# A change to a kernel

A Trainium2 kernel in Tile for eight cores. Each change is traced through the code before it is run; then its result is given, and at the end why.

## The inputs

From the reference program:

~~~python
kernel_name = 'mk_adaln_d1_jaxref_r4_270ce2'
~~~

The reference program's inputs, by name, type and shape, before any split over the cores:

~~~text
L0_attn_x: bfloat16 [16, 512, 256]
L0_attn_Wq: bfloat16 [256, 256]
L0_attn_bq: bfloat16 [256]
L0_attn_Wk: bfloat16 [256, 256]
L0_attn_bk: bfloat16 [256]
L0_attn_Wv: bfloat16 [256, 256]
L0_attn_bv: bfloat16 [256]
L0_attn_Wpos: bfloat16 [256, 256]
L0_attn_bpos: bfloat16 [256]
L0_attn_Wo: bfloat16 [256, 256]
L0_attn_bo: bfloat16 [256]
L0_ffn_router_w: bfloat16 [16, 256]
L0_ffn_router_b: bfloat16 [16]
L0_ffn_w1: bfloat16 [1024, 256]
L0_ffn_b1: bfloat16 [1024]
L0_ffn_w2: bfloat16 [256, 1024]
L0_ffn_b2: bfloat16 [256]
L0_c: bfloat16 [16, 256]
L0_wmod: bfloat16 [256, 1536]
~~~

## The kernel

This version passes the check below.

~~~python
from contextlib import ExitStack
import ml_dtypes
import numpy as np
import concourse.tile as tile
from concourse import bass, mybir
from concourse.kernels.custom_comms.operand import get_peer_info
from concourse.libnrt import PhysicalAddress, logical_to_physical_core_id
AF = mybir.ActivationFunctionType
ALU = mybir.AluOpType
BF = mybir.dt.bfloat16
F32 = mybir.dt.float32
AXES = ("core_a", "core_b", "hbm")
B, T, D, H, DH = 2, 512, 256, 16, 16
NF = 55
BIG = 1.0e30
def input_shard_spec():
    return {"L0_attn_x": (AXES, None, None), "L0_c": (AXES, None)}
def _tables():
    w = 1 / 10000.0 ** (2 * np.arange(128) / 256)
    nk = 40
    n = NF - nk
    u = (np.arange(n) + 0.5) / (n - 0.5)
    th = np.concatenate([w[:nk], w[nk] * np.sin(u * np.pi * 0.3) / np.sin(np.pi * 0.3)])
    t = np.arange(T)
    def fit(fn):
        basis, target = fn(np.outer(th, t)), fn(np.outer(w, t))
        a = np.vstack([basis.T, np.eye(NF) * 1e-6])
        r = np.vstack([target.T, np.zeros((NF, 128))])
        sol = np.linalg.lstsq(a, r, rcond=None)[0].T
        assert abs(sol @ basis - target).max() < 1e-6
        return sol
    cc, cs = fit(np.cos), fit(np.sin)
    c, s = np.cos(np.outer(th, t)), np.sin(np.outer(th, t))
    TC = np.zeros((128, T))
    TS = np.zeros((128, T))
    BAS = np.zeros((128, T))
    TC[:NF], TC[NF : 2 * NF], TC[112:] = c, c, 1.0
    TS[:NF], TS[NF : 2 * NF] = s, s
    BAS[:NF], BAS[NF : 2 * NF], BAS[2 * NF] = c, s, 1.0
    CM = np.zeros((256, 2, 128))
    CM[1::2, 0, :NF] = cc
    CM[0::2, 0, NF : 2 * NF] = -cs
    CM[0::2, 1, :NF] = cs
    CM[1::2, 1, NF : 2 * NF] = cc
    IC = np.zeros((128, 2, 128))
    par = np.zeros((128, 2))
    for p in range(128):
        IC[p, 0, 112 + p % 16] = 1.0
        par[p, (p // 16) % 2] = 1.0
    EX = np.zeros((128, 8, 128))
    for i in range(16):
        EX[i, i // 2, 64 * (i % 2) : 64 * (i % 2) + 64] = 1.0
    first = np.concatenate(
        [CM.reshape(2, 128, 256).transpose(1, 0, 2).reshape(128, 512), IC.reshape(128, 256), par], axis=1
    )
    second = np.concatenate([TC, TS, BAS], axis=1)
    cast = lambda a: np.ascontiguousarray(a.astype(ml_dtypes.bfloat16))
    return cast(np.eye(128)), cast(first), cast(second), cast(EX[:16].reshape(16, 1024))
def kernel(tc, ins, outs):
    nc = tc.nc
    PE, V, S, G = nc.tensor, nc.vector, nc.scalar, nc.gpsimd
    out = outs[0]
    x = ins["L0_attn_x"]
    eye, first, second, ex = _tables()
    eye_d = nc.inline_tensor(eye, name="tab_eye")
    first_d = nc.inline_tensor(first, name="tab_first")
    second_d = nc.inline_tensor(second, name="tab_second")
    ex_d = nc.inline_tensor(ex, name="tab_ex")
    with (
        tc.sbuf_pool(name="cst", bufs=1) as cp,
        tc.sbuf_pool(name="wrk", bufs=2) as wp,
        tc.psum_pool(name="ps", bufs=1) as pp,
    ):
        recv = cp.tile([128, 8, 8, 256], BF, name="recv")
        every = cp.tile([128, 8, 16], BF, name="every")
        with ExitStack() as stack, tc.collective(replica_groups=[list(range(8))], shared_outs=[recv[:], every[:]], sems=7) as cc:
            _body(tc, nc, ins, out, x, eye_d, first_d, second_d, ex_d, cp, wp, pp, recv, every, cc, stack)
def _body(tc, nc, ins, out, x, eye_d, first_d, second_d, ex_d, cp, wp, pp, recv, every, cc, stack):
    PE, V, S, G = nc.tensor, nc.vector, nc.scalar, nc.gpsimd
    bc = lambda ap, shape: ap.broadcast_to(shape)
    dp = tc.tile_pool(name="dram", bufs=1, space=bass.MemoryType.DRAM)
    dp = stack.enter_context(dp)
    def work(shape, dt=F32, name="work"):
        return pp.tile(shape, dt, name=name, tag="work", bufs=3)
    S.preload_act_table_set("natural_log_exp_and_others")
    loads_late = []
    def loadw(key, eng, late=False):
        w = ins[key]
        n = w.shape[1]
        t = cp.tile([128, w.shape[0] // 128, n], BF, name=key)
        f = lambda: eng.dma_start(out=t[:], in_=w[:, :].rearrange("(c p) n -> p c n", p=128))
        loads_late.append(f) if late else f()
        return t
    def loadb(key, n, eng, late=False):
        t = cp.tile([128, n], BF, name=key)
        f = lambda: eng.dma_start(out=t[:], in_=ins[key][:].partition_broadcast(128))
        loads_late.append(f) if late else f()
        return t
    c_sb = cp.tile([2, 256], BF, name="c_sb")
    nc.sync.dma_start(out=c_sb[:], in_=ins["L0_c"][:, :])
    xt = [cp.tile([128, 4, 256], BF, name=f"x{b}") for b in range(B)]
    xv = [x[b].rearrange("(t p) d -> p t d", p=128) for b in range(B)]
    for i in (0, 2):
        nc.sync.dma_start(out=xt[0][:, i : i + 2, :], in_=xv[0][:, i : i + 2, :])
    ident_t = cp.tile([128, 128], BF, name="ident")
    nc.sync.dma_start(out=ident_t[:], in_=eye_d[:, :])
    ident = ident_t[:]
    wmod_d = ins["L0_wmod"][:, :].rearrange("(c p) n -> p c n", p=128)
    wmod = cp.tile([128, 2, 1536], BF, name="wmod")
    nc.sync.dma_start(out=wmod[:, :, 0:512], in_=wmod_d[:, :, 0:512])
    wpos = loadw("L0_attn_Wpos", nc.scalar)
    cst1 = cp.tile([128, 770], BF, name="cst1")
    nc.scalar.dma_start(out=cst1[:], in_=first_d[:, :])
    CM = cst1[:, 0:512].rearrange("p (c n) -> p c n", c=2)
    IC = cst1[:, 512:768]
    wk = loadw("L0_attn_Wk", nc.sync)
    wq = loadw("L0_attn_Wq", nc.scalar)
    bqP = cp.tile([128, 2], BF, name="bqP")
    with nc.allow_non_contiguous_dma("256 bias elements"):
        nc.scalar.dma_start(out=bqP[:], in_=ins["L0_attn_bq"][:].rearrange("(c p) -> p c", p=128))
    cst2 = cp.tile([128, 1024], BF, name="cst2")
    nc.sync.dma_start(out=cst2[:], in_=second_d[:, 0:1024])
    TC, TS = cst2[:, 0:512], cst2[:, 512:1024]
    R = cp.tile([128, 16, 512], BF, name="R")
    def basis(q):
        nc.sync.dma_start(
            out=R[0:112, 4 * q : 4 * q + 4, :],
            in_=second_d[0:112, 1024:1536].unsqueeze(1).broadcast_to([112, 4, 512]),
        )
    basis(0)
    wv = loadw("L0_attn_Wv", nc.sync)
    bvB = loadb("L0_attn_bv", 256, nc.sync)
    nc.sync.dma_start(out=xt[1][:], in_=xv[1])
    w1 = loadw("L0_ffn_w1", nc.sync)
    nc.sync.dma_start(out=wmod[:, :, 512:1536], in_=wmod_d[:, :, 512:1536])
    loads_late += [lambda: basis(1), lambda: basis(2)]
    wo = loadw("L0_attn_Wo", nc.sync, late=True)
    boB = loadb("L0_attn_bo", 256, nc.sync, late=True)
    loads_late.append(lambda: basis(3))
    w2 = loadw("L0_ffn_w2", nc.sync, late=True)
    rw = cp.tile([16, 256], BF, name="rw")
    loads_late.append(lambda: nc.sync.dma_start(out=rw[:], in_=ins["L0_ffn_router_w"][:, :]))
    EX = cp.tile([128, 1024], BF, name="EX")
    G.memset(EX[:], 0.0)
    loads_late.append(lambda: nc.sync.dma_start(out=EX[0:16, :], in_=ex_d[:, :]))
    loads_late.append(lambda: nc.sync.dma_start(out=EX[16:17, :], in_=ins["L0_ffn_b1"][:].unsqueeze(0)))
    b2B = loadb("L0_ffn_b2", 256, nc.sync, late=True)
    rbB = loadb("L0_ffn_router_b", 16, nc.sync, late=True)
    eps = cp.tile([128, 1], F32, name="eps")
    V.memset(eps[:], 1e-5)
    WL = cp.tile([128, 2, 2, 256], BF, name="WL")
    WB = cp.tile([128, 2, 256], BF, name="WB")
    parF = cp.tile([128, 2], F32, name="parF")
    def wl_start():
        ps = pp.tile([128, 4, 256], F32, name="S", tag="S", bufs=2)
        for c in range(2):
            for k in range(2):
                PE.matmul(ps[:, c, :], lhsT=wpos[:, k, c * 128 : c * 128 + 128], rhs=CM[:, k, :], start=k == 0, stop=k == 1)
        return ps
    def wl(ps):
        V.tensor_copy(out=parF[:], in_=cst1[:, 768:770])
        for c in range(2):
            V.tensor_tensor(out=WB[:, c, :], in0=ps[:, c, :], in1=IC, op=ALU.add)
        for c in range(2):
            for par in range(2):
                G.tensor_scalar(out=WL[:, par, c, :], in0=WB[:, c, :], scalar1=parF[:, par : par + 1], scalar2=None, op0=ALU.mult)
    class Norm:
        def __init__(self, src, n, dst):
            self.src, self.n, self.dst = src, n, dst
            self.st = wp.tile([128, n, 6], F32, name="st", tag=f"st{n}")
            self.mv = wp.tile([128, n, 2], F32, name="mv", tag=f"mv{n}")
            self.rs = wp.tile([128, n], F32, name="rs", tag=f"rs{n}")
        def stats(self):
            for i in range(self.n):
                V.bn_stats(out=self.st[:, i, :], in_=self.src[:, i, :])
            for i in range(self.n):
                V.bn_aggr(out=self.mv[:, i, :], in_=self.st[:, i, :])
        def rstd(self):
            S.activation(self.rs[:], self.mv[:, :, 1], AF.Ln, bias=eps[:])
            S.activation(self.rs[:], self.rs[:], AF.Exp, scale=-0.5)
        def apply(self):
            for i in range(self.n):
                (G if (self.n, i) == (2, 1) or (self is norm[1] and i == 3) else V).tensor_scalar(
                    out=self.dst[:, i, :], in0=self.src[:, i, :], scalar1=self.mv[:, i, 0:1], scalar2=self.rs[:, i : i + 1],
                    op0=ALU.subtract, op1=ALU.mult,
                )
    modT = cp.tile([128, 4, 2, 2], F32, name="modT")
    def mod_cols(slot, idx):
        ps = work([128, 2, 2, 2])
        for i in range(2):
            for dc in range(2):
                for k in range(2):
                    col = (idx + i) * 256 + dc * 128
                    PE.matmul(ps[:, i, dc, :], lhsT=wmod[:, k, col : col + 128], rhs=cT[:, k, :], start=k == 0, stop=k == 1)
        V.tensor_copy(out=modT[:, slot, :, :], in_=ps[:, 0, :, :])
        V.tensor_scalar(out=modT[:, slot + 1, :, :], in0=ps[:, 1, :, :], scalar1=1.0, scalar2=None, op0=ALU.add)
    zero = cp.tile([128, 512], BF, name="zero")
    V.memset(zero[:], 0.0)
    def warm(n):
        ps = work([128, 512])
        for _ in range(n):
            PE.matmul(ps[:], lhsT=zero[:, 0:128], rhs=zero[:], start=True, stop=True)
    warm(8)
    psc = work([128, 2, 2])
    for k in range(2):
        PE.matmul(psc[:, k, :], lhsT=c_sb[:, k * 128 : k * 128 + 128], rhs=ident[0:2, 0:2], start=True, stop=True)
    cF = cp.tile([128, 2, 2], F32, name="cF")
    th = cp.tile([128, 2, 2], F32, name="th")
    cT = cp.tile([128, 2, 2], BF, name="cT")
    xns = [cp.tile([128, 4, 256], BF, name=f"xn{b}") for b in range(B)]
    norm = [Norm(xt[b], 4, xns[b]) for b in range(B)]
    norm[0].stats()
    V.tensor_copy(out=cF[:], in_=psc[:])
    S.activation(th[:], cF[:], AF.Exp, scale=-1.0)
    norm[0].rstd()
    V.tensor_scalar(out=th[:], in0=th[:], scalar1=1.0, scalar2=None, op0=ALU.add)
    V.reciprocal(out=th[:], in_=th[:])
    V.tensor_tensor(out=cT[:], in0=th[:], in1=cF[:], op=ALU.mult)
    norm[0].apply()
    wl_products = wl_start()
    mod_cols(0, 0)
    warm(3)
    cB = cp.tile([128, 2, 2, 128], BF, name="cB")
    for b in range(B):
        G.tensor_copy(out=cB[:, :, b, :], in_=bc(cT[:, :, b : b + 1], [128, 2, 128]))
    QT = [cp.tile([128, 2, 512], BF, name=f"QT{b}") for b in range(B)]
    KT = [cp.tile([128, 2, 512], BF, name=f"KT{b}") for b in range(B)]
    VT = [cp.tile([128, 4, 16, 17], BF, name=f"VT{b}") for b in range(B)]
    def prep(b):
        xn = xns[b]
        hT = wp.tile([128, 2, 512], BF, name="hT", tag="hT")
        def tr(c):
            ps = work([128, 512], BF)
            for i in range(4):
                PE.transpose(ps[:, i * 128 : i * 128 + 128], xn[:, i, c * 128 : c * 128 + 128], ident)
            sc1, sc2 = modT[:, 1, c, b : b + 1], modT[:, 0, c, b : b + 1]
            if c == 0:
                V.tensor_scalar(out=hT[:, c, :], in0=ps[:], scalar1=sc1, scalar2=sc2, op0=ALU.mult, op1=ALU.add)
            else:
                S.activation(hT[:, c, :], ps[:], AF.Identity, scale=sc1, bias=sc2)
        def kproj(c):
            ps = work([128, 512])
            for k in range(2):
                PE.matmul(ps[:], lhsT=wk[:, k, c * 128 : c * 128 + 128], rhs=hT[:, k, :], start=k == 0, stop=k == 1)
            S.activation(KT[b][:, c, :], ps[:], AF.Copy)
            if b == 1:
                nc.sync.dma_start(out=kds[c][:], in_=KT[b][:, c, :])
                return
            h0 = 8 * c
            if c == 0:
                for h in range(4):
                    nc.sync.dma_start(out=R[112:128, h, :], in_=KT[b][16 * h : 16 * h + 16, c, :])
                h0 = 4
            n = 8 * c + 8 - h0
            kd = dp.tile([n * 16, 512], BF, name="kd", tag=f"kd{c}{b}")
            nc.sync.dma_start(out=kd[:], in_=KT[b][128 - 16 * n : 128, c, :])
            nc.sync.dma_start(out=R[112:128, h0 : h0 + n, :], in_=kd[:].rearrange("(h d) k -> d h k", d=16))
        def qproj(c):
            ps = work([128, 512])
            for k in range(2):
                PE.matmul(ps[:], lhsT=wq[:, k, c * 128 : c * 128 + 128], rhs=hT[:, k, :], start=k == 0, stop=k == 1)
            if b == 0 and c == 0:
                V.tensor_scalar(out=QT[b][:, c, 0:256], in0=ps[:, 0:256], scalar1=bqF[:, c : c + 1], scalar2=None, op0=ALU.add)
                S.activation(QT[b][:, c, 256:512], ps[:, 256:512], AF.Identity, bias=bqF[:, c : c + 1])
            else:
                S.activation(QT[b][:, c, :], ps[:], AF.Identity, bias=bqF[:, c : c + 1])
        def vproj(i):
            ps = work([128, 2, 256])
            for ii in range(2):
                for k in range(2):
                    PE.matmul(ps[:, ii, :], lhsT=hT[:, k, (i + ii) * 128 : (i + ii) * 128 + 128], rhs=wv[:, k, :], start=k == 0, stop=k == 1)
            V.tensor_tensor(
                out=VT[b][:, i : i + 2, :, 0:16], in0=ps[:].rearrange("p t (h d) -> p t h d", d=16),
                in1=bc(bvB[:].rearrange("p (h d) -> p h d", d=16).unsqueeze(1), [128, 2, 16, 16]), op=ALU.add,
            )
        return {
            name + str(i): (lambda f=f, i=i: f(i))
            for name, f in (("tr", tr), ("k", kproj), ("q", qproj), ("v", vproj)) for i in ((0, 2) if name == "v" else (0, 1))
        }
    kds = [dp.tile([128, 512], BF, name=f"kds{c}") for c in range(2)]
    def kload(c):
        nc.sync.dma_start(out=R[112:128, 8 * c : 8 * c + 8, :], in_=kds[c][:].rearrange("(h d) k -> d h k", d=16))
    bqF = cp.tile([128, 2], F32, name="bqF")
    V.tensor_copy(out=bqF[:], in_=bqP[:])
    for b in range(B):
        G.memset(VT[b][:, :, :, 16:17], 1.0)
    mbs = [cp.tile([128, 2, 128], BF, name=f"mb{i}") for i in range(2)]
    mbTs = [cp.tile([128, 256], BF, name=f"mbT{i}") for i in range(2)]
    for i in range(2):
        G.memset(mbs[i][:], 0.0)
        G.memset(mbs[i][:, :, 16:17], 1.0)
        G.memset(mbTs[i][:], 0.0)
    woG = [cp.tile([128, 2, 256], BF, name=f"woG{b}") for b in range(B)]
    w2G = [cp.tile([128, 8, 256], BF, name=f"w2G{b}") for b in range(B)]
    xg = [cp.tile([128, 4, 256], F32, name=f"xg{b}") for b in range(B)]
    b2G = [cp.tile([128, 256], F32, name=f"b2G{b}") for b in range(B)]
    w1T = cp.tile([128, 2, 1024], BF, name="w1T")
    w2T = cp.tile([128, 8, 256], BF, name="w2T")
    rwT = cp.tile([128, 2, 16], BF, name="rwT")
    def gate(b, k, idx):
        g0 = wp.tile([128, 256], F32, name="g0", tag="g0")
        sg = wp.tile([128, 256], F32, name="sg", tag="sg")
        gg = wp.tile([128, 256], BF, name="gg", tag="gg")
        def clamp():
            ps = work([128, 256])
            for kk in range(2):
                PE.matmul(ps[:], lhsT=cB[:, kk, b, :], rhs=wmod[:, kk, idx * 256 : idx * 256 + 256], start=kk == 0, stop=kk == 1)
            V.tensor_scalar(out=sg[:], in0=ps[:], scalar1=0.0, scalar2=0.5, op0=ALU.is_ge, op1=ALU.subtract)
            V.scalar_tensor_tensor(out=g0[:], in0=ps[:], scalar=4.0, in1=sg[:], op0=ALU.mult, op1=ALU.mult)
            V.scalar_tensor_tensor(out=gg[:], in0=g0[:], scalar=0.5, in1=sg[:], op0=ALU.max, op1=ALU.mult)
        if k == 0:
            def scale():
                G.tensor_tensor(out=woG[b][:], in0=wo[:], in1=bc(gg[:].unsqueeze(1), [128, 2, 256]), op=ALU.mult)
                G.tensor_tensor(out=g0[:], in0=gg[:], in1=boB[:], op=ALU.mult)
            def bias(i):
                G.tensor_tensor(out=xg[b][:, i : i + 2, :], in0=xt[b][:, i : i + 2, :], in1=bc(g0[:].unsqueeze(1), [128, 2, 256]), op=ALU.add)
            return [clamp, scale, lambda: bias(0), lambda: bias(2)]
        def scale2(q):
            G.tensor_tensor(
                out=w2G[b][:, 2 * q : 2 * q + 2, :], in0=w2T[:, 2 * q : 2 * q + 2, :],
                in1=bc(gg[:].unsqueeze(1), [128, 2, 256]), op=ALU.mult,
            )
            if q == 0:
                G.tensor_tensor(out=b2G[b][:], in0=gg[:], in1=b2B[:], op=ALU.mult)
        return [clamp] + [lambda q=q: scale2(q) for q in range(4)]
    def t1(c, half):
        ps = work([128, 512], BF)
        for i in range(4):
            PE.transpose(ps[:, i * 128 : i * 128 + 128], w1[:, 4 * half + i, c * 128 : c * 128 + 128], ident)
        V.tensor_copy(out=w1T[:, c, half * 512 : half * 512 + 512], in_=ps[:])
    def t2(q):
        ps = work([128, 2, 256], BF)
        for i in range(2):
            for c in range(2):
                m = 2 * q + i
                PE.transpose(ps[:, i, c * 128 : c * 128 + 128], w2[:, c, m * 128 : m * 128 + 128], ident)
        V.tensor_copy(out=w2T[:, 2 * q : 2 * q + 2, :], in_=ps[:])
    def trw():
        ps = work([128, 2, 16], BF)
        for c in range(2):
            PE.transpose(ps[:, c, :], rw[:, c * 128 : c * 128 + 128], ident[0:16, 0:16])
        V.tensor_copy(out=rwT[:], in_=ps[:])
    Lt, prods = {}, {}
    def lmult(i, s, ps):
        r = 32 * i
        for par in range(2):
            PE.matmul(
                ps[:, par, :], lhsT=WL[r : r + 32, par, 0, 128 * s : 128 * s + 128],
                rhs=QT[0][r : r + 32, 0, 0:256], start=True, stop=True,
            )
    def ltimes(u, q, i, s, ps):
        q0 = 256 * (u % 2)
        t = wp.tile([128, 2, 256], BF, name=f"t{s}", tag=f"t{s}", bufs=3)
        V.tensor_tensor(out=t[:], in0=ps[:], in1=bc((TC, TS)[s][:, q0 : q0 + 256].unsqueeze(1), [128, 2, 256]), op=ALU.mult)
        prods[u, q, i, s] = t
    def ladd(u, q, i, eng):
        if i == 0:
            Lt[u, q] = wp.tile([128, 4, 256], BF, name="L", tag="L", bufs=4)
        eng.tensor_tensor(out=Lt[u, q][:, 2 * i : 2 * i + 2, :], in0=prods[u, q, i, 0][:], in1=prods[u, q, i, 1][:], op=ALU.add)
    def lbuild(u, q, s):
        b, q0, c = u // 2, 256 * (u % 2), q // 2
        pst = [work([128, 2, 256]) for _ in range(2)]
        for par in range(2):
            for i in range(2):
                r = 32 * (2 * (q % 2) + i)
                PE.matmul(
                    pst[i][:, par, :], lhsT=WL[r : r + 32, par, c, 128 * s : 128 * s + 128],
                    rhs=QT[b][r : r + 32, c, q0 : q0 + 256], start=True, stop=True,
                )
        for i in range(2):
            ltimes(u, q, i, s, pst[i])
            if s == 1:
                ladd(u, q, i, G)
    passes = [(0, 0, 2), (0, 2, 2), (1, 0, 2), (1, 2, 1), (1, 3, 1)]
    avs = pp.tile([128, 3, 2, 4, 17], F32, name="av", tag="av", bufs=1)
    Ot, Pt = {}, {}
    rcs = cp.tile([128, 8, 16], F32, name="rcs")
    Y = cp.tile([128, 8, 256], BF, name="Y")
    ones = cp.tile([128, 1], BF, name="ones")
    V.memset(ones[:], 1.0)
    def scores(p, h):
        b, t0, n = passes[p]
        ps = pp.tile([128, 4, n * 128], F32, name="S", tag="S", bufs=2, padded_shape=[128, 4, 256])
        L = Lt[2 * b + t0 // 2, h // 4]
        o = t0 % 2 * 128
        for kt in range(4):
            PE.matmul(ps[:, kt, :], lhsT=R[:, h, kt * 128 : kt * 128 + 128], rhs=L[:, h % 4, o : o + n * 128], start=True, stop=True)
        Pt[p, h] = wp.tile([128, 4, n * 128], BF, name="P", tag=f"P{n}", bufs=4)
        S.activation(Pt[p, h][:], ps[:], AF.Exp, scale=0.25)
    def values(p, h):
        b, t0, n = passes[p]
        P = Pt.pop((p, h))
        av = avs[:, (4 * p + h // 4) % 3]
        for qt in range(n):
            for kt in range(4):
                PE.matmul(
                    av[:, qt, h % 4, :], lhsT=P[:, kt, qt * 128 : qt * 128 + 128], rhs=VT[b][:, kt, h, :],
                    start=kt == 0, stop=kt == 3,
                )
        if h == 0:
            Ot[p] = cp.tile([128, n, 256], BF, name=f"O{p}")
        if h % 4 == 3:
            rc = rcs[:, 4 * b + t0 : 4 * b + t0 + n, h - 3 : h + 1]
            V.reciprocal(out=rc, in_=av[:, 0:n, :, 16])
            V.tensor_tensor(
                out=Ot[p][:, :, (h - 3) * 16 : h * 16 + 16].rearrange("p q (h d) -> p q h d", d=16), in0=av[:, 0:n, :, 0:16],
                in1=bc(rc.unsqueeze(3), [128, n, 4, 16]), op=ALU.mult,
            )
    def post(p):
        b, t0, n = passes[p]
        qts = range(n)
        tile = lambda name, shape, dt, bufs=2: wp.tile(shape, dt, name=name, tag=f"{name}{n}", bufs=bufs)
        OT = tile("OT", [128, 2, n * 128], BF)
        x1 = tile("x1", [128, n, 256], F32)
        x1b = tile("x1b", [128, n, 256], F32)
        xn2 = tile("xn2", [128, n, 256], BF)
        h2T = tile("h2T", [128, 2, n * 128], BF)
        hid = tile("hid", [128, 8, n * 128], BF, 1)
        y = Y[:, 4 * b + t0 : 4 * b + t0 + n, :]
        mb, mbT = mbs[p % 2], mbTs[p % 2]
        nm = Norm(x1, n, xn2)
        def s0():
            ps = work([128, 2, n * 128], BF)
            for c in range(2):
                for qt in qts:
                    PE.transpose(ps[:, c, qt * 128 : qt * 128 + 128], Ot[p][:, qt, c * 128 : c * 128 + 128], ident)
            V.tensor_copy(out=OT[:], in_=ps[:])
        def s1():
            ps = work([128, n, 256])
            for qt in qts:
                for c in range(2):
                    PE.matmul(ps[:, qt, :], lhsT=OT[:, c, qt * 128 : qt * 128 + 128], rhs=woG[b][:, c, :], start=c == 0, stop=c == 1)
            V.tensor_tensor(out=x1[:], in0=ps[:], in1=xg[b][:, t0 : t0 + n, :], op=ALU.add)
            nm.stats()
        def s2():
            nm.rstd()
            nm.apply()
            G.tensor_tensor(out=x1b[:], in0=x1[:], in1=bc(b2G[b][:].unsqueeze(1), [128, n, 256]), op=ALU.add)
        def s3():
            ps = work([128, 2, n * 128], BF)
            for c in range(2):
                for qt in qts:
                    PE.transpose(ps[:, c, qt * 128 : qt * 128 + 128], xn2[:, qt, c * 128 : c * 128 + 128], ident)
            sc1, sc2 = [modT[:, 3, c, b : b + 1] for c in range(2)], [modT[:, 2, c, b : b + 1] for c in range(2)]
            V.tensor_scalar(out=h2T[:, 0, :], in0=ps[:, 0, :], scalar1=sc1[0], scalar2=sc2[0], op0=ALU.mult, op1=ALU.add)
            S.activation(h2T[:, 1, :], ps[:, 1, :], AF.Identity, scale=sc1[1], bias=sc2[1])
        def s4():
            ps = work([128, n, 16])
            for qt in qts:
                for c in range(2):
                    PE.matmul(ps[:, qt, :], lhsT=h2T[:, c, qt * 128 : qt * 128 + 128], rhs=rwT[:, c, :], start=c == 0, stop=c == 1)
            lg = tile("lg", [128, n, 16], F32)
            mx = tile("mx", [128, n, 8], F32)
            mr = tile("mr", [128, n, 16], F32)
            V.tensor_tensor(out=lg[:], in0=ps[:], in1=bc(rbB[:].unsqueeze(1), [128, n, 16]), op=ALU.add)
            for qt in qts:
                V.max(out=mx[:, qt, :], in_=lg[:, qt, :])
            V.memset(mx[:, :, 4:8], -3.0e38)
            for qt in qts:
                V.match_replace(out=mr[:, qt, :], in_to_replace=mx[:, qt, :], in_values=lg[:, qt, :], imm_value=3.0e38)
            V.tensor_scalar(out=mb[:, 0:n, 0:16], in0=mr[:], scalar1=2.9e38, scalar2=-BIG, op0=ALU.is_lt, op1=ALU.mult)
        def s5():
            pm = work([128, n * 128], BF)
            for qt in qts:
                PE.transpose(pm[:, qt * 128 : qt * 128 + 128], mb[:, qt, :], ident)
            V.tensor_copy(out=mbT[0:17, 0 : n * 128], in_=pm[0:17, :])
        def f1(mp):
            ps = work([128, 2, n * 128])
            for i in range(2):
                m = 2 * mp + i
                for c in range(2):
                    PE.matmul(ps[:, i, :], lhsT=w1T[:, c, m * 128 : m * 128 + 128], rhs=h2T[:, c, :], start=c == 0, stop=False)
                PE.matmul(ps[:, i, :], lhsT=EX[:, m * 128 : m * 128 + 128], rhs=mbT[:, 0 : n * 128], start=False, stop=True)
            S.activation(hid[:, 2 * mp : 2 * mp + 2, :], ps[:], AF.Relu)
        fps = {}
        def f2(qt):
            if qt == 0:
                fps[0] = work([128, n, 256])
            ps = fps[0]
            for m in range(8):
                PE.matmul(ps[:, qt, :], lhsT=hid[:, m, qt * 128 : qt * 128 + 128], rhs=w2G[b][:, m, :], start=m == 0, stop=m == 7)
            V.tensor_tensor(out=y[:, qt, :], in0=ps[:, qt, :], in1=x1b[:, qt, :], op=ALU.add)
        return [s0, s1, s2, s3, s4, s5] + [lambda mp=mp: f1(mp) for mp in range(4)] + [lambda qt=qt: f2(qt) for qt in qts]
    fine = cp.tile([128, 8, 16], F32, name="fine")
    mine = cp.tile([128, 16], BF, name="mine")
    least = cp.tile([128, 1], BF, name="least")
    bad = cp.tile([1, 1], mybir.dt.int32, name="bad")
    def compare(slot, n):
        f = fine[:, slot : slot + n, :]
        V.tensor_scalar(out=f, in0=rcs[:, slot : slot + n, :], scalar1=1e20, scalar2=None, op0=ALU.is_lt)
        V.scalar_tensor_tensor(out=f, in0=rcs[:, slot : slot + n, :], scalar=1e-20, in1=f, op0=ALU.is_gt, op1=ALU.mult)
    def tell():
        V.tensor_reduce(out=mine[:], in_=fine[:].rearrange("p t h -> p h t"), op=ALU.min, axis=mybir.AxisListType.X)
        cc.remote_dma_broadcast_einops(every[:], mine[:], remote_sem=cc.sems[5], repeat="R p f -> S p R f")
        cc.wait_inc(cc.sems[5], 16, acquire=[every[:]])
    def judge():
        V.tensor_reduce(out=least[:], in_=every[:], op=ALU.min, axis=mybir.AxisListType.XY)
        ps = work([1, 1])
        PE.matmul(ps[:], lhsT=least[:], rhs=ones[:], start=True, stop=True)
        V.tensor_scalar(out=bad[:], in0=ps[:], scalar1=127.5, scalar2=None, op0=ALU.is_lt)
    def verdict():
        return nc.values_load(bad[0:1, 0:1], min_val=0, max_val=1, skip_runtime_bounds_check_because="a flag made by a comparison")
    def safe_attention(p):
        b, t0, n = passes[p]
        u, o = 2 * b + t0 // 2, t0 % 2 * 128
        q0 = 256 * (u % 2) + o
        for q in range(4):
            c = q // 2
            L = wp.tile([128, 4, 256], BF, name="Lsafe", tag="P2", bufs=4)
            for i in range(2):
                r = 32 * (2 * (q % 2) + i)
                t = []
                for k, tab in ((0, TC), (1, TS)):
                    ps = work([128, 2, n * 128])
                    for par in range(2):
                        PE.matmul(
                            ps[:, par, :], lhsT=WL[r : r + 32, par, c, 128 * k : 128 * k + 128],
                            rhs=QT[b][r : r + 32, c, q0 : q0 + n * 128], start=True, stop=True,
                        )
                    t.append(wp.tile([128, 2, 256], BF, name=f"tsafe{k}", tag=f"t{k}", bufs=3))
                    V.tensor_tensor(
                        out=t[k][:, :, 0 : n * 128], in0=ps[:], in1=bc(tab[:, q0 : q0 + n * 128].unsqueeze(1), [128, 2, n * 128]), op=ALU.mult
                    )
                V.tensor_tensor(
                    out=L[:, 2 * i : 2 * i + 2, 0 : n * 128], in0=t[0][:, :, 0 : n * 128], in1=t[1][:, :, 0 : n * 128], op=ALU.add
                )
            for h in range(4 * q, 4 * q + 4):
                for qt in range(n):
                    ps = pp.tile([128, 512], F32, name="S", tag="S", bufs=2, padded_shape=[128, 1024])
                    PE.matmul(ps[:], lhsT=L[:, h % 4, qt * 128 : qt * 128 + 128], rhs=R[:, h, :], start=True, stop=True)
                    top = wp.tile([128, 1], F32, name="top", tag="top")
                    V.tensor_reduce(out=top[:], in_=ps[:], op=ALU.max, axis=mybir.AxisListType.X)
                    V.tensor_scalar(out=top[:], in0=top[:], scalar1=-0.25, scalar2=None, op0=ALU.mult)
                    P = wp.tile([128, 512], BF, name="Psafe", tag="P1", bufs=4)
                    S.activation(P[:], ps[:], AF.Exp, scale=0.25, bias=top[:])
                    pt = work([128, 4, 128], BF)
                    for kt in range(4):
                        PE.transpose(pt[:, kt, :], P[:, kt * 128 : kt * 128 + 128], ident)
                    PT = wp.tile([128, 4, 128], BF, name="PT", tag="P1", bufs=4)
                    V.tensor_copy(out=PT[:], in_=pt[:])
                    pv = work([128, 17])
                    for kt in range(4):
                        PE.matmul(pv[:], lhsT=PT[:, kt, :], rhs=VT[b][:, kt, h, :], start=kt == 0, stop=kt == 3)
                    rc = wp.tile([128, 1], F32, name="rcsafe", tag="rcsafe")
                    V.reciprocal(out=rc[:], in_=pv[:, 16:17])
                    V.tensor_scalar(out=Ot[p][:, qt, h * 16 : h * 16 + 16], in0=pv[:, 0:16], scalar1=rc[:], scalar2=None, op0=ALU.mult)
    def repair(flag):
        with tc.If(flag > 0):
            for p in range(len(passes)):
                b = passes[p][0]
                if p in (0, 2):
                    for h in range(16):
                        nc.sync.dma_start(out=R[112:128, h, :], in_=KT[b][16 * (h % 8) : 16 * (h % 8) + 16, h // 8, :])
                safe_attention(p)
                for f in post(p):
                    f()
            cc.remote_dma_broadcast_einops(recv[:], Y[:], remote_sem=cc.sems[6], repeat="R p t d -> S p R t d")
            cc.wait_inc(cc.sems[6], 16, acquire=[recv[:]])
            for b in range(B):
                for t in range(4):
                    nc.sync.dma_start(
                        out=out.rearrange("(r b) (t p) d -> b t p r d", b=2, p=128)[b, t], in_=recv[:, :, 4 * b + t, :]
                    )
    def send(ps, stored):
        for arm in tc.SwitchCoreId([mybir.EngineType.Pool, mybir.EngineType.SP], n=128):
            rank = arm.logical % 8
            root = PhysicalAddress.from_phys(logical_to_physical_core_id(arm.logical - rank))
            if rank:
                peer = get_peer_info(arm.pa, root)
                for p in ps:
                    b, t0, n = passes[p]
                    t0 += 4 * b
                    cc.remote_dma(
                        recv[:, rank, t0 : t0 + n, :], Y[:, t0 : t0 + n, :], remote_sem=cc.sems[p], pid=peer.peer_pid,
                        routing_id=peer.peer_routing_id, dma_engine_mask=peer.peer_dma_mask,
                    )
            else:
                arrivals = 0
                for r in range(1, 8):
                    pa = PhysicalAddress.from_phys(logical_to_physical_core_id(arm.logical + r))
                    arrivals += bin(get_peer_info(pa, arm.pa).peer_dma_mask).count("1")
                if 0 in ps:
                    cc.wait_entry_barrier(synchronizes=[recv[:]])
                for p in ps:
                    b, t0, n = passes[p]
                    nc.sync.dma_start(
                        out=out[b].rearrange("(t p) d -> p t d", p=128)[:, t0 : t0 + n, :], in_=Y[:, 4 * b + t0 : 4 * b + t0 + n, :]
                    )
                for p in stored:
                    b, t0, n = passes[p]
                    cc.wait_inc(cc.sems[p], arrivals, acquire=[recv[:, :, 4 * b + t0 : 4 * b + t0 + n, :]])
                    for t in range(t0, t0 + n):
                        nc.sync.dma_start(
                            out=out.rearrange("(r b) (t p) d -> b t p r d", b=2, p=128)[b, t, :, 1:8, :],
                            in_=recv[:, 1:8, 4 * b + t, :],
                        )
    engines = {mybir.EngineType.PE, mybir.EngineType.Activation, mybir.EngineType.DVE, mybir.EngineType.Pool, mybir.EngineType.SP}
    order = stack.enter_context(tc.manual_schedule(engines=engines))
    p0, p1 = prep(0), prep(1)
    p0["tr0"]()
    p0["tr1"]()
    wl(wl_products)
    p0["k0"]()
    for f in loads_late:
        f()
    p0["q0"]()
    pst = [pp.tile([128, 4, 256], F32, name="S", tag="S", bufs=2) for _ in range(2)]
    for i in range(2):
        for k in range(2):
            lmult(i, k, pst[i][:, 2 * k : 2 * k + 2, :])
    for i in range(2):
        for k in range(2):
            ltimes(0, 0, i, k, pst[i][:, 2 * k : 2 * k + 2, :])
        ladd(0, 0, i, V)
    g00, g01 = gate(0, 0, 2), gate(0, 1, 5)
    T1 = [lambda c=c, q=q: t1(c, q) for q in range(2) for c in range(2)]
    T2 = [lambda q=q: t2(q) for q in range(4)]
    side0 = [
        [p0["v0"]], [p0["v2"]], [p0["k1"]], [p0["q1"]], [T1[0], norm[1].stats], [T1[1], norm[1].rstd],
        [T1[2], norm[1].apply], [T1[3], g00[0]], [p1["tr0"], g00[1]], [p1["tr1"], g00[2]], [T2[0], g00[3]], [T2[1], lambda: mod_cols(2, 3)],
        [T2[2], trw, g01[0]], [T2[3], g01[1]], [p1["k0"], g01[2]], [p1["k1"], g01[3]],
    ]
    lbuild(0, 1, 0)
    slots = [[[] for _ in range(16)] for _ in passes] + [[[]]]
    for i, fs in enumerate(side0):
        slots[0][i] += fs
    def place(fs, at):
        for f, i in zip(fs, at):
            slots[i // 16][i % 16].append(f)
    prev = None
    for p in range(len(passes)):
        if p:
            at = (2, 4, 5, 6, 8, 9, 10, 11, 12, 13, 14, 15)
            if p == 3:
                at = (2, 4, 6, 8, 10, 12, 13, 14, 16, 18, 20, 21)
            place(post(p - 1) + [lambda p=p: send((p - 1,), (p - 2,) if p > 1 else ())], [16 * p + i for i in at[: 10 + passes[p - 1][2]] + ((22,) if p == 3 else (16,))])
        if p == 1:
            place([g01[4], p1["q0"], p1["q1"], p1["v0"], p1["v2"]] + gate(1, 0, 2) + gate(1, 1, 5), [16 + i for i in (0, 0, 1, 3, 5, 6, 7, 8, 9, 10, 11, 12, 13, 14)])
        for h in range(16):
            scores(p, h)
            for f in slots[p][h]:
                f()
            if h % 2:
                nu, nq = divmod(4 * p + (h + 1) // 4 + 1, 4)
                if nu < 4 and p < 4:
                    lbuild(nu, nq, 0 if h % 4 == 3 else 1)
            if prev is not None:
                values(*prev)
            if p == 1 and h == 8:
                kload(0)
            if p == 2 and h == 0:
                kload(1)
            if (p, h) == (4, 1):
                compare(0, 7)
            prev = (p, h)
    values(*prev)
    for f in slots[5][0]:
        f()
    tail = post(4)
    for i, f in enumerate(tail):
        f()
        if i == 1:
            compare(7, 1)
            tell()
        if i == 6:
            judge()
    flag = verdict()
    send((4,), (3, 4))
    repair(flag)
~~~

## The check

Each version is built for the chip and then run in the instruction-level simulator with its race detector on. The run must end, and the outputs must be finite and agree with the reference within bounds. A version can fail by a data race, a semaphore race, a deadlock, NaN or inf, wrong values, a read of memory that it has not written, or a refusal by the build. The simulator fills memory that was never written with NaN and refuses most reads of bytes that still belong to an earlier tile. Tile gives a tile its slot at its first write; tiles of one tag take their slots in the order in which the code first writes them, while other ready work may be reordered; a deadlock over slots is found when the kernel is built. The race detector takes semaphore waits and drains, with what follows from them, as order. Queue order serves between TensorE's matmuls and transposes, except in the row-tile case below; on another engine it does not order a compute instruction's write after an earlier compute instruction's read, whatever the distance. It also counts as data races, when nothing orders them, two engines on one PSUM bank and 32-partition quadrant, reads included; two matmuls from different row tiles of one tiling mode into one bank and quadrant; and two Pool instructions in which different Q7 cores both read or both write the same 16 partitions, the cores being counted from each operand's start partition. A wait on an engine's compute instruction covers its earlier compute instructions. Most reads of SBUF or PSUM bytes last written under another tensor's name are refused, padding included.

## Change 1, to the kernel above

~~~diff
--- before.py
+++ after.py
@@ -487,7 +487,7 @@
     bad = cp.tile([1, 1], mybir.dt.int32, name="bad")
     def compare(slot, n):
         f = fine[:, slot : slot + n, :]
-        V.tensor_scalar(out=f, in0=rcs[:, slot : slot + n, :], scalar1=1e20, scalar2=None, op0=ALU.is_lt)
+        V.tensor_scalar(out=f, in0=rcs[:, slot : slot + n, :], scalar1=1e-30, scalar2=None, op0=ALU.is_lt)
         V.scalar_tensor_tensor(out=f, in0=rcs[:, slot : slot + n, :], scalar=1e-20, in1=f, op0=ALU.is_gt, op1=ALU.mult)
     def tell():
         V.tensor_reduce(out=mine[:], in_=fine[:].rearrange("p t h -> p h t"), op=ALU.min, axis=mybir.AxisListType.X)
~~~

### Trace

1. The diff has one hunk. In `compare`, the first `V.tensor_scalar` on `fine` takes `scalar1=1e-30` in place of `1e20`, with `op0=ALU.is_lt` unchanged. It touches `fine` and `rcs`, both F32 `[128, 8, 16]`. No tag, bank, semaphore or shape is altered.

2. What does `compare` now leave? The first line gives f = (rcs < 1e-30). The second gives f = (rcs > 1e-20) * f. No finite value satisfies both, so f is 0. For rcs = 0.002 the first factor is 0; for rcs = 1e-35 the second is 0. `compare(0, 7)` and `compare(7, 1)` fill slots 0..6 and 7, so `fine` is all written and all 0.

3. What follows on each core? `mine` is 0, and `tell` broadcasts it. After `cc.wait_inc(cc.sems[5], 16, acquire=[every[:]])`, `every` is 0 on all eight cores. `least` is 0, the matmul with `ones` gives 0, and `0 < 127.5` makes `bad` 1. That lies inside `min_val=0, max_val=1`. Every core therefore takes `tc.If(flag > 0)`, so no core waits alone for the sems[6] broadcasts. The question becomes whether the repair gives the right output cleanly.

4. Does R hold the right keys? For p = 0 and p = 2 the loop reloads `R[112:128, h, :]` from `KT[b][16 * (h % 8) : ..., h // 8, :]`. Head 0 takes rows 0..15 of chunk 0, head 9 rows 16..31 of chunk 1, head 15 rows 112..127 of chunk 1. Passes 0 and 1 use batch 0; passes 2, 3 and 4 use batch 1. The basis rows 0..111 are untouched. This closes.

5. Is `safe_attention` the same arithmetic? For p = 0, q0 = 0; for p = 1, u = 1 and q0 = 256; for p = 4, u = 3, o = 128, q0 = 384. Each `ps` has one r, so a tile holds one row tile's output, at most 2 KiB in one bank. Both `t` tiles are added into L before reading. For n = 1 only columns 0..127 are written, and only `qt = 0` reads them. No unwritten bytes are read.

6. The softmax uses `bias=top[:]` with top = -0.25 * max, so the exponent is at most about 0 and the denominator is about 1 or more. P is transposed, PT multiplies VT with its ones column, and the result is divided by that column. That equals the earlier unshifted softmax up to rounding. `Ot[p]` is fully rewritten: 16 heads of 16 columns for each qt.

7. Do slots or widths clash? `Lsafe` is `[128, 4, 256]` under `P2`; `Psafe` and `PT` are 512 BF elements under `P1` with four buffers, at most two live. `Ssafe`-style scores write 512 floats, one bank, with `padded_shape=[128, 1024]`. `pt` and `pv` are two of three `work` slots. The code in the branch was already built, and the change adds no allocation. No cycle or space trouble appears.

8. Does `post(p)` work twice? `woG`, `w2G`, `xg`, `b2G` are single constant tiles, never rewritten after their making. `mb[:, 0:n, 0:16]` is rewritten before each transpose. Y is written again while earlier sends may read it; Tile tracks that local read against the write. Values repeat.

9. Is `recv` safe? On rank 0, `send((4,), (3, 4))` reads `recv[:, 1:8, ...]` into `out` after `wait_inc`. Peers later write the same bytes by `cc.remote_dma_broadcast_einops(recv[:], Y[:], ...)`. What orders a peer's write after the root's read? The `tell` exchange does not: the root's `tell` precedes those reads in the code. No printed semaphore runs back from the root. Tile does have ready signals of a collective, for which its peers wait; whether this call issues one after the root's last read lies in the helper, whose lines are left out. Step 9 stays open, and it is the only place not closed by a printed line.

10. Arrival and output: sems[6] is used only here, and `wait_inc(cc.sems[6], 16, acquire=[recv[:]])` matches the form and count of the sems[5] broadcast. `recv` is then complete, and all 2 x 4 `(b, t)` slices for eight ranks go to `out`. On rank 0 these rewrite local DRAM already stored by SP. The Trainium skill's DMA page says that a queue does not order such writes and a completion wait does; Tile supplies that wait for accesses it traces.

11. Weighing: the change forces the fallback on all cores, and that fallback recomputes correct, finite values. NaN, deadlock and refusal are unlikely. The riskiest access is the peers' second write into the root's `recv`; a data race there is the chief alternative. `cc.wait_inc(cc.sems[6], 16, acquire=[recv[:]])` closes the following read. The forecast is a pass, with that reservation.

Verdict before the run: it passes the check (chance of passing: 56 in 100).

### Result

The version failed with a data race.

~~~text
concourse.bass_interp.WorkerRaceCondition: Worker process crashed during simulation: 1 (exit code 1)
Worker 1 raised bass_rust.RaceCondition: Multi-core race on recv_103: prior op issued by core 0, current op issued by core 6 (detected on core 0)
WRITE(recv_103) without proper synchronization with prior op READ(recv_103) that updates DMAHW2_88 to 96, but this WRITE only waited on DMAHW2_88 >= 80. The prior op is SDMA packets on HWDGE queue of SP (qSPDynamicHW) engines 0,1,2,3,4,5,6,7,8,9,10,11,12,13,14,15 (#38 on engine 0).
Prior Instruction I-1940 :  SP DMACopy wait:S[Pool_sequencer_88]>=1 out=[dt.bfloat16@out_set+262144:[[256, 128], [262144, 7], [1, 256]]] in=[dt.bfloat16@recv_103_set+2048:[[16384, 128], [2048, 7], [1, 256]]] queue=qSPDynamicHW mode=Copy oob_is_err=True cce_op=AluOpType.bypass single_packet=False ant_dge_precooked=True  update:S[DMAHW2_88]+=16 layer=timed_kernel
Current Instruction I-7171 :  PL RemoteDMABroadcastHostgenTriggerAnt out=[dt.bfloat16@recv_103_set:[[16384, 128], [1, 16384]]] in=[dt.bfloat16@Y_259_set:[[2048, 128], [1, 2048]]] contiguous_bytes=4096 remote_sem=107 remote_sem_name=collective_6_88 local_sem_update=SyncUpdate(sync_type='semaphore', id=124, ant_name='DMAHOSTGEN3_88', update_mode='sem-add-imm', update_value=16, update_reg=None) src_stride_d=0 src_stride_i=262144 src_stride_j=0 dst_stride_s=4096 dst_stride_i=262144 dst_stride_j=0 dim_i=128 dim_j=1 dst_shared=False cce=0 cce_dtype=0 replica_group_size=8 port_peer_only=False  layer= [cut]
Prior Instruction Traceback:
File "kernel.py", line 77, in kernel
_body(tc, nc, ins, out, x, eye_d, first_d, second_d, ex_d, cp, wp, pp, recv, every, cc, stack)
File "kernel.py", line 642, in _body
f()
File "kernel.py", line 636, in <lambda>
place(post(p - 1) + [lambda p=p: send((p - 1,), (p - 2,) if p > 1 else ())], [16 * p + i for i in at[: 10 + passes[p - 1][2]] + ((22,) if p == 3 else (16,))])
~~~

## Trying a fix

Step 9 of the trace left this fault open. I-1940 is SP's read of core 0's `recv` in `send((1,), (0,))`, raising DMAHW2_88 to 96. I-7171 is core 6's `Y` broadcast for `sems[6]`, ordered only behind 80. A token sent after all those reads must hold every broadcast.

~~~diff
--- before.py
+++ after.py
@@ -74,7 +74,8 @@
         recv = cp.tile([128, 8, 8, 256], BF, name="recv")
         every = cp.tile([128, 8, 16], BF, name="every")
-        with ExitStack() as stack, tc.collective(replica_groups=[list(range(8))], shared_outs=[recv[:], every[:]], sems=7) as cc:
-            _body(tc, nc, ins, out, x, eye_d, first_d, second_d, ex_d, cp, wp, pp, recv, every, cc, stack)
-def _body(tc, nc, ins, out, x, eye_d, first_d, second_d, ex_d, cp, wp, pp, recv, every, cc, stack):
+        again = cp.tile([128, 8, 16], BF, name="again")
+        with ExitStack() as stack, tc.collective(replica_groups=[list(range(8))], shared_outs=[recv[:], every[:], again[:]], sems=8) as cc:
+            _body(tc, nc, ins, out, x, eye_d, first_d, second_d, ex_d, cp, wp, pp, recv, every, again, cc, stack)
+def _body(tc, nc, ins, out, x, eye_d, first_d, second_d, ex_d, cp, wp, pp, recv, every, again, cc, stack):
     PE, V, S, G = nc.tensor, nc.vector, nc.scalar, nc.gpsimd
     bc = lambda ap, shape: ap.broadcast_to(shape)
@@ -555,4 +556,8 @@
                 for f in post(p):
                     f()
+            V.memset(recv[:], 0.0)
+            V.tensor_copy(out=mine[:], in_=recv[:, 0, 0, 0:16])
+            cc.remote_dma_broadcast_einops(again[:], mine[:], remote_sem=cc.sems[7], repeat="R p f -> S p R f")
+            cc.wait_inc(cc.sems[7], 16, acquire=[again[:]], block_collective=True)
             cc.remote_dma_broadcast_einops(recv[:], Y[:], remote_sem=cc.sems[6], repeat="R p t d -> S p R t d")
             cc.wait_inc(cc.sems[6], 16, acquire=[recv[:]])
~~~

The `memset` of `recv` waits for the arrivals and SP reads of all five passes. The copy into `mine` and its broadcast follow it, and the blocking wait for 16 holds each core's `Y` broadcast until all eight tokens are in. `again` and `sems[7]` serve once, so no second round overlaps the first. The risks are 256 more bytes in a nearly full SBUF, a helper that treats a local write to `recv` otherwise, and faults later in the fallback that the race hid. Chance of passing: 72 in 100.

The patched version passed the check.

The pass confirms that the handshake orders the root's reads before the `Y` broadcasts, which cures the fault for the check; the patched version was not run on a chip. "must hold every broadcast" is slightly too strong: by the code the broadcasts of cores 1 to 7 write slots of rank 0's `recv` that SP has read, and each of them must wait for the root's token, while rank 0's own broadcast writes slot 0, which no earlier store reads. A separate destination would do as well. For the reported fault the other seven tokens, and the hold on rank 0's own broadcast, are extra order, but the patch's own `memset` of `recv` and copy from it on every core need them. The forced fallback stays; clearing the whole `recv` and 256 bytes per partition are the price.

## Why change 1 failed

The rule that decides: a peer's write must be ordered after the root's completed read. The receiver's own `wait_inc` gives no such order, since it makes that core's later accesses to the buffers in `acquire=` wait for the count and signals nothing back to the senders. Before change 1 the flag stays 0, so the second write never runs.

Bytes the early store might tear are replaced when the branch's eight stores rewrite `out`, so by the code the overlap alone would not change the final `out`.

On a chip. Only the checker objects to this; by the code and the pages no harm to the result on a chip follows (not run).

The trace in hindsight. Step 9 asked the right question and found no semaphore running back, but then supposed that a ready signal might supply the order and left the question open. Step 11 named the race as the chief alternative, yet forecast a pass; the `wait_inc` it cites guards only the receiver's reading afterwards.

Step 9 also looked only at `send((4,), (3, 4))`. The store reported comes from an earlier call, placed before `tell` in the code, and that place is not completion before it: `tell` depends on `mine` and waits for nothing on `recv`. Steps 2 and 3 had already shown that the broadcast must run, so the missing edge called for a forecast of failure.

Step 7 speaks of `Ssafe`-style scores; that tile is named `S`. Steps 2 to 6 hold: the patched version keeps the forced branch and agrees with the reference.

To carry over. When a change makes a once-idle branch run, and that branch pushes into a peer's buffer that the receiver has read, look for an edge from the receiver's completed reads back to each sender; the receiver's own `wait_inc` with `acquire=` is not one.
